# A change to a kernel

A Trainium2 kernel in raw Bass. Each change is traced through the code before it is run; then its result is given, and at the end why.

## The inputs

From the reference program:

~~~python
kernel_name = 'mk_prb_d2_jaxref_r8_e8c3ec'
~~~

The reference program's inputs, by name, type and shape:

~~~text
L0_attn_x: float32 [8, 512, 128]
L0_attn_W_qkv: float32 [384, 128]
L0_attn_W_o: float32 [128, 128]
L0_attn_log_gamma: float32 [16]
L0_ffn_Wqkv: float32 [6, 128, 3072]
L0_ffn_q_scale: float32 [6, 64]
L0_ffn_k_scale: float32 [6, 64]
L0_ffn_Wo: float32 [6, 1024, 128]
L0_ffn_ln_g: float32 [6, 128]
L0_ffn_ln_b: float32 [6, 128]
L0_ffn_W1: float32 [6, 128, 682]
L0_ffn_b1: float32 [6, 682]
L0_ffn_W2: float32 [6, 341, 128]
L0_ffn_b2: float32 [6, 128]
L1_attn_wq_w: float32 [128, 128]
L1_attn_wq_b: float32 [128]
L1_attn_wk_w: float32 [128, 128]
L1_attn_wk_b: float32 [128]
L1_attn_wv_w: float32 [128, 128]
L1_attn_wv_b: float32 [128]
L1_attn_wo_w: float32 [128, 128]
L1_attn_wo_b: float32 [128]
L1_ffn_W_fc: float32 [512, 128]
L1_ffn_ln_w: float32 [512]
L1_ffn_ln_b: float32 [512]
L1_ffn_W_proj: float32 [128, 512]
~~~

## The kernel

This version passes the check below. Parts that the changes do not touch are left out, as marked.

~~~python
import concourse.bass as bass
from concourse import mybir
from contextlib import ExitStack
import numpy as np
FP32 = mybir.dt.float32
BF16 = mybir.dt.bfloat16
F32R = mybir.dt.float32r
ALU = mybir.AluOpType
ACT = mybir.ActivationFunctionType
AX = mybir.AxisListType
D = 128
SEQS = 8
L = 512
TOK = SEQS * L
CH = 512
TILE = 128
TPS = L // TILE
HEADS = 16
DK = D // HEADS
SLOT = 32
SPLIT = 3
MROW = SPLIT * DK
QUADS = HEADS * SLOT // 128
LN_EPS = 1e-5
DEPTH = 6
DH = 64
INNER = HEADS * DH
PAIRS = HEADS // 2
WIN = 32
WPT = TILE // WIN
HID = 341
HT = 3
HW = [128, 128, HID - 256]
PAD = 64
SEQP = L + 1
# ... lines 36 to 40 left out
def stand_alone(engine, passed):
    engine.sem_inc(passed, 1)
def layernorm_stage(nc, ps, sem, tag, src, dst, ones, eps, src2=None):
    with ExitStack() as c:
        sq = c.enter_context(nc.sbuf_tensor(f"sq_{tag}", [128, TOK], FP32))
# ... lines 46 to 90 left out
def retention_stage(nc, ps, sem, w, xn, xr, eps):
    with ExitStack() as c:
        def sb(name, shape, dt=FP32):
            return c.enter_context(nc.sbuf_tensor(f"ret_{name}", shape, dt))
# ... lines 95 to 104 left out
        qt = sb("qt", [128, QUADS, L], F32R)
        kt = sb("kt", [128, QUADS, L], F32R)
# ... lines 107 to 111 left out
        at = sb("at", [128, 2, TPS, L])
# ... lines 113 to 123 left out
        proj_done = sem("ret_proj_done")
        qk_read = sem("ret_qk_read")
        qk_ready = sem("ret_qk_ready")
        ksq_done = sem("ret_ksq_done")
# ... lines 128 to 139 left out
        PY = ps[:, 6 * CH:7 * CH]
        PO = ps[:, 7 * CH:8 * CH]
        NQK = 2 * QUADS
        UNITS = NQK + 2 * TPS
        with nc.Block() as block:
# ... lines 145 to 154 left out
            def _(pool):
                nc.gpsimd.tensor_copy(xcur[:, :], xn(0)).then_inc(x_ready, 1)
                pool.wait_ge(power_ready, 1)
                nc.gpsimd.affine_select(out=decay[:, :, :], in_=decay[:, :, :], compare_op=ALU.is_ge, fill=0.0,
                                        base=0, pattern=[[0, HEADS], [1, L]],
# ... lines 160 to 164 left out
            def _(pe):
                def score(b, h):
                    g, r = h // 4, SLOT * (h % 4)
                    for j in range(TPS):
                        pe.wait_ge(weights_done, (b * HEADS + h) * TPS + (0 if h == 0 else j + 1 - TPS))
                        t0 = min(j * TILE, L - 2 * TILE)
                        nc.tensor.matmul(PS[j][:, 0:L - t0], kt[r:r + SLOT, g, j * TILE:(j + 1) * TILE],
                                         qt[r:r + SLOT, g, t0:L], start=True, stop=True).then_inc(scores_done, 1)
                def weigh(b, h):
# ... lines 174 to 176 left out
                    for j in range(TPS):
                        pe.wait_ge(weights_done, (b * HEADS + h) * TPS + (j + 1))
                        last = nc.tensor.matmul(PY[r:r + SLOT, j * TILE:L], vp[:, j, h * SLOT:(h + 1) * SLOT],
# ... lines 180 to 183 left out
                with pe.Fori(0, SEQS) as b:
# ... lines 185 to 212 left out
                    for g in range(QUADS):
                        last = nc.tensor.matmul(PO, wo[:, g, :], yt[:, g, :],
# ... lines 215 to 273 left out
            def _(act):
# ... lines 275 to 279 left out
                for h in range(HEADS):
                    last = nc.scalar.activation(decay[:, h, :], lag[:, :], ACT.Exp, scale=small[:, h:h + 1])
# ... lines 282 to 297 left out
def softmax_stage(nc, ps, sem, w, xn, xr, ident):
    with ExitStack() as c:
        def sb(name, shape, dt=FP32):
            return c.enter_context(nc.sbuf_tensor(f"sm_{name}", shape, dt))
        NP = 4 * QUADS
# ... lines 303 to 308 left out
        rope = sb("rope", [128, 4, L])
        bsel = sb("bsel", [128, 128])
        xcur = sb("xcur", [128, L])
        raw = sb("raw", [128, 2 * QUADS, L])
# ... lines 313 to 322 left out
        pool_passed = sem("sm_pool_passed")
        x_ready = sem("sm_x_ready")
        proj_done = sem("sm_proj_done")
# ... lines 326 to 332 left out
        q_ready = sem("sm_q_ready")
        keyed_done = sem("sm_keyed_done")
        exp_done = sem("sm_exp_done")
# ... lines 336 to 344 left out
        PY = ps[:, 6 * CH:7 * CH]
        PO = ps[:, 7 * CH:8 * CH]
        UNITS = NP + TPS
        with nc.Block() as block:
# ... lines 349 to 368 left out
            def _(pe):
# ... lines 370 to 385 left out
                def transposed_maxima(b, g):
# ... lines 387 to 391 left out
                    for i in range(TPS):
                        last = nc.tensor.transpose(PO[:, i * TILE:(i + 1) * TILE], nmax[:, g, i, :], ident[:, :])
# ... lines 394 to 407 left out
                def weigh(b, h):
# ... lines 409 to 411 left out
                    for j in range(TPS):
                        pe.wait_ge(exp_done, (b * HEADS + h) * TPS + (j + 1))
                        last = nc.tensor.matmul(PY[r:r + SLOT, :], vp[:, j, h * SLOT:(h + 1) * SLOT],
                                                pt[:, h % 2, j, :], start=(j == 0), stop=(j == TPS - 1))
                    last.then_inc(y_done, 1)
                pe.wait_ge(loaded, 144)
                pe.wait_ge(nmax_zero, 1)
                with pe.Fori(0, SEQS) as b:
                    pe.wait_ge(x_ready, b + 1)
                    for u in range(UNITS):
                        pe.wait_ge(proj_read, b * UNITS + max(u - 1, 0))
                        if u < NP:
                            g, kind = (u // 2) % QUADS, 2 * (u // (2 * QUADS)) + u % 2
                            nc.tensor.matmul(PQ[u % 2], wp[:, kind, g * 128:(g + 1) * 128], xcur[:, :],
                                             start=True, stop=True).then_inc(proj_done, 1)
                        else:
                            t = u - NP
                            nc.tensor.matmul(PQ[u % 2], xcur[:, t * TILE:(t + 1) * TILE], wv[:, :],
                                             start=True, stop=True).then_inc(proj_done, 1)
                    maxima(b, 0)
                    pe.wait_ge(proj_read, b * UNITS + UNITS)
# ... lines 433 to 444 left out
                    for g in range(QUADS):
                        pe.wait_ge(norm_done, b * QUADS + (g + 1))
                        last = nc.tensor.matmul(PO, wo[:, g, :], yt[:, g, :], start=(g == 0), stop=(g == QUADS - 1))
                    last.then_inc(out_done, 1)
            @block.vector
            def _(dve):
                dve.wait_ge(loaded, 144)
                dve.wait_ge(nmax_zero, 1)
                with dve.Fori(0, SEQS) as b:
                    def unite(i):
                        dve.wait_ge(hi_ready, b * 2 * QUADS + (i + 1))
                        nc.vector.scalar_tensor_tensor(qk[:, i, :], qk[:, i, :].bitcast(FP32),
                                                       split[:, i // QUADS, 0:1], part[:, i, :], ALU.mult,
                                                       ALU.add).then_inc(qk_ready, 1)
                    for u in range(UNITS):
                        dve.wait_ge(proj_done, b * UNITS + (u + 1))
                        if u < NP:
                            g, kind = (u // 2) % QUADS, 2 * (u // (2 * QUADS)) + u % 2
                            nc.vector.scalar_tensor_tensor((raw, part)[u % 2][:, u // 2, :], PQ[u % 2],
                                                           bp[:, kind, g:g + 1], rope[:, kind, :], ALU.add,
                                                           ALU.mult).then_inc(proj_read, 1)
                        else:
                            nc.vector.tensor_tensor(vp[:, u - NP, :], PQ[u % 2], bv[:, :],
                                                    ALU.add).then_inc(proj_read, 1)
                        if u >= 4 and u % 2 == 0:
                            unite((u - 4) // 2)
                    def take_maxima(g):
                        for i in range(TPS):
                            for r in range(4):
                                n = (g * TPS + i) * 4 + r
                                dve.wait_ge(scores_done, b * HEADS * TPS + (n + 1))
                                nc.vector.tensor_reduce(nmax[:, g, i, r * SLOT + MROW:r * SLOT + MROW + 1],
                                                        PS[r],
                                                        AX.X, ALU.max, negate=True).then_inc(max_done, 1)
                    take_maxima(0)
                    for g in range(QUADS):
# ... lines 481 to 483 left out
                        nc.vector.tensor_tensor(qk[:, g, :], qk[:, g, :].bitcast(FP32), PO,
                                                ALU.add).then_inc(q_ready, 1)
# ... lines 486 to 488 left out
                    for g in range(QUADS):
                        dve.wait_ge(rden_done, b * QUADS + (g + 1))
                        nc.vector.tensor_tensor(yt[:, g, :], yt[:, g, :], rden[:, g, :], ALU.mult).then_inc(norm_done, 1)
                    dve.wait_ge(out_done, b + 1)
                    nc.vector.scalar_tensor_tensor(xr(b), PO, bo[:, 0:1], xr(b), ALU.add, ALU.add).then_inc(out_read, 1)
            @block.scalar
            def _(act):
                act.wait_ge(loaded, 144)
                with act.Fori(0, SEQS) as b:
                    for i in range(2 * QUADS):
                        act.wait_ge(rot_ready, b * 2 * QUADS + (i + 1))
                        nc.scalar.activation(qk[:, i, :], raw[:, i, :], ACT.Copy)
                        nc.scalar.activation(part[:, i, :], raw[:, i, :], ACT.Copy,
                                             scale=split[:, i // QUADS, 1:2]).then_inc(hi_ready, 1)
                    for h in range(HEADS):
                        for j in range(TPS):
# ... lines 505 to 507 left out
                            nc.scalar.activation(pt[:, h % 2, j, :], PS[j], ACT.Exp).then_inc(exp_done, 1)
                        if h % 4 == 3:
                            g = h // 4
                            act.wait_ge(y_done, b * HEADS + (h + 1))
                            nc.scalar.activation(yt[:, g, :], PY, ACT.Copy).then_inc(y_read, 1)
def transformer_stage(nc, ps, sem, w, xa, xb, ones, eps, ident):
    with ExitStack() as c:
        def sb(name, shape, dt=FP32):
            return c.enter_context(nc.sbuf_tensor(f"tr_{name}", shape, dt))
        NQKV = TPS * SEQS + 1
        UNITS = 8
        QKV0 = 3 * INNER
# ... lines 520 to 527 left out
        qks = sb("qks", [128, 2, DH])
        base = sb("base", [128, 4, TPS, DH])
        rope = sb("rope", [128, 4, TPS, DH])
        identb = sb("identb", [128, 128], BF16)
        mask = sb("mask", [128, 2, PAIRS * 2 * WIN], BF16)
        half = sb("half", [128, 2 * HEADS])
        xs = sb("xs", [128, 2, WIN + TILE])
        va = sb("va", [128, 2, INNER])
# ... lines 536 to 541 stand in the diff
        kt = sb("kt", [128, 2, PAIRS, WIN + TILE])
        mx = sb("mx", [128, 2, PAIRS])
        nb = sb("nb", [128, 2, PAIRS])
        pw = sb("pw", [128, HEADS + 1, 2 * WIN])
        rs = sb("rs", [128, HEADS])
        rr = sb("rr", [128, HEADS])
        pt = sb("pt", [128, HEADS, TILE])
        on = sb("on", [128, INNER])
# ... lines 550 to 553 left out
        fsd = qm[:, :, :, :].rearrange("p a b c -> p (a b c)")
# ... lines 555 to 557 left out
        pool_passed = sem("tr_pool_passed")
        attn_loaded = sem("tr_attn_loaded")
        mlp_loaded = sem("tr_mlp_loaded")
        init_done = sem("tr_init_done")
        scales_done = sem("tr_scales_done")
        xs_ready = sem("tr_xs_ready")
        proj_done = sem("tr_proj_done")
# ... lines 565 to 571 stand in the diff
        norms_ready = sem("tr_norms_ready")
        k_ready = sem("tr_k_ready")
        turn_done = sem("tr_turn_done")
        turn_read = sem("tr_turn_read")
        kprev_done = sem("tr_kprev_done")
# ... lines 577 to 579 left out
        exp_done = sem("tr_exp_done")
# ... lines 581 to 585 left out
        xb_ready = sem("tr_xb_ready")
# ... lines 587 to 598 left out
        mlp_done = sem("tr_mlp_done")
        xa_ready = sem("tr_xa_ready")
        P2 = [ps[:, 0:CH], ps[:, CH:2 * CH]]
        PT = [ps[:, 2 * CH:3 * CH], ps[:, 3 * CH:4 * CH]]
# ... lines 603 to 608 stand in the diff
                       (b1[:, :], "tr_b1"), (b2[:, :], "tr_b2"), (lng[:, :], "tr_lng"), (lnb[:, :], "tr_lnb"))
        CONST_LOADS = 48
        ATTN_LOADS = 16 * (len(attn_weights) + 1)
        MLP_LOADS = 16 * len(mlp_weights)
        def tile_heads(ap):
            return ap.rearrange("p (h d) -> p h d", d=DH)
        with nc.Block() as block:
            @block.sync
            def _(sp):
                sp.dma_start(base[:, :, :, :], w["c_xpos"]).then_inc(const_loaded, 16)
                sp.dma_start(identb[:, :], w["c_identb"]).then_inc(const_loaded, 16)
                sp.dma_start(mask[:, :, :], w["c_mask"]).then_inc(const_loaded, 16)
                with sp.Fori(0, DEPTH) as l:
                    sp.wait_ge(xb_ready, l * 2 * SEQS)
                    for dst, name in attn_weights:
                        sp.dma_start(dst, w[name][bass.ds(l * 128, 128), :]).then_inc(attn_loaded, 16)
                    sp.dma_start(qks[:, :, :].rearrange("p a b -> p (a b)"),
                                 w["tr_qks"][bass.ds(l * 128, 128), :]).then_inc(attn_loaded, 16)
                    sp.wait_ge(xa_ready, l * SEQS)
                    for dst, name in mlp_weights:
# ... lines 629 to 713 stand in the diff
                                    r = slice(64 * e, 64 * e + 64)
                                    for wi in range(WPT):
                                        last = nc.tensor.matmul(
                                            PS[e][wi * WIN:(wi + 1) * WIN, hp * 2 * WIN:(hp + 1) * 2 * WIN],
                                            qt[r, hp, wi * WIN:(wi + 1) * WIN],
                                            kt[r, par, hp, wi * WIN:(wi + 2) * WIN],
                                            start=False, stop=(hp == PAIRS - 1), skip_group_check=True)
# ... lines 721 to 727 stand in the diff
                                for i in range(4):
                                    h = 4 * k + i
                                    last = nc.tensor.transpose(bank[:, i * 128:(i + 1) * 128],
                                                               pw[:, h:h + 2, :].rearrange("p a b -> p (a b)"),
                                                               ident[:, :])
                                last.then_inc(turn_done, 1)
                            pe.wait_ge(on_ready, n * 2)
# ... lines 735 to 741 stand in the diff
                                            r = slice(64 * up, 64 * up + 64)
                                            last = nc.tensor.matmul(
                                                PV[hh][wi * WIN:(wi + 1) * WIN, (h % 8) * DH:(h % 8 + 1) * DH],
                                                pt[r, (h - up) % HEADS, wi * WIN:(wi + 1) * WIN],
# ... lines 746 to 753 stand in the diff
                                    last = nc.tensor.transpose(bank[:, i * 128:(i + 1) * 128], on[:, a:a + 128],
# ... lines 755 to 761 stand in the diff
                                                        start=(hp == 0), stop=(hp == PAIRS - 1))
                            last.then_inc(wo_done, 1)
                    with pe.Fori(0, SEQS) as i:
                        pe.wait_ge(xf_ready, l * SEQS + (i + 1))
# ... lines 766 to 773 left out
                    stand_alone(pe, pe_passed)
                    with pe.Fori(0, SEQS // 2) as i2:
                        for par in range(2):
# ... lines 777 to 779 left out
                            for j in range(HT):
                                for kind in range(2):
                                    pe.wait_ge((gelu_done, hid_ready)[kind], ch * HT)
                                    at = (1 - kind) * HID + j * 128
                                    nc.tensor.matmul(ps[0:HW[j], (2 * j + kind) * CH:(2 * j + kind + 1) * CH],
                                                     w1[:, at:at + HW[j]], xf[:, bass.ds(i * CH, CH)],
                                                     start=True, stop=True).then_inc(hid_done, 1)
                            pe.wait_ge(xa_ready, ch - par)
                            for j in range(HT):
                                pe.wait_ge(hid_ready, ch * HT + (j + 1))
                                last = nc.tensor.matmul(PV[par], w2[0:HW[j], j, :], hb[0:HW[j], par, j, :],
                                                        start=(j == 0), stop=(j == HT - 1))
                            last.then_inc(mlp_done, 1)
            @block.vector
            def _(dve):
                def shift(par, b, t):
                    c0 = b * SEQP + (PAD + 1 + t * TILE - WIN)
# ... lines 797 to 826 stand in the diff
                    h = DH // 2
                    for s in range(2):
                        row = qks[:, s, :].unsqueeze(1)
                        nc.vector.tensor_tensor(rope[:, 2 * s, :, :], base[:, 2 * s, :, :],
                                                row.broadcast_to([128, TPS, DH]), ALU.mult)
                        nc.vector.tensor_tensor(rope[:, 2 * s + 1, :, 0:h], base[:, 2 * s + 1, :, 0:h],
                                                row[:, :, h:DH].broadcast_to([128, TPS, h]), ALU.mult)
                        last = nc.vector.tensor_tensor(rope[:, 2 * s + 1, :, h:DH], base[:, 2 * s + 1, :, h:DH],
                                                       row[:, :, 0:h].broadcast_to([128, TPS, h]), ALU.mult)
                    last.then_inc(scales_done, 1)
                    dve.wait_ge(scales_done, l + 1)
# ... lines 838 to 844 stand in the diff
                            seq = l * SEQS + b
                            n = seq * TPS + p
                            par = p % 2
                            dve.wait_ge(proj_done, q * UNITS)
                            shift(1 - par, b + (p + 1) // TPS, (p + 1) % TPS)
                            dve.wait_ge(scores_done, n + 1)
                            for e in range(2):
                                nc.vector.tensor_reduce(mx[:, e, :], PS[e].rearrange("p (h j) -> p h j", j=2 * WIN),
                                                        AX.X, ALU.max).then_inc(max_done, 1)
                            dve.wait_ge(max_done, n * 2 + 2)
                            dve.wait_ge(norms_ready, q + 1)
                            nc.vector.scalar_tensor_tensor(
                                nb[:, :, :], mx[:, :, :], -1.0,
                                rn[:, par, 0:HEADS].rearrange("p (h e) -> p e h", e=2), ALU.mult,
# ... lines 859 to 867 stand in the diff
                                nc.vector.tensor_tensor(
                                    tile_heads(on[:, hh * CH:(hh + 1) * CH]), tile_heads(PV[hh]),
                                    rr[:, hh * 8:(hh + 1) * 8].unsqueeze(2).broadcast_to([128, 8, DH]),
                                    ALU.mult).then_inc(on_ready, 1)
                        for k in range(2):
                            dve.wait_ge(wo_done, (l * SEQS + b) * 2 + (k + 1))
                            cols = bass.ds(b * SEQP + (PAD + 1 + k * (L // 2)), L // 2)
                            nc.vector.tensor_tensor(xb[:, cols], PT[k][:, 0:L // 2], xa[:, cols],
                                                    ALU.add).then_inc(xb_ready, 1)
                    dve.wait_ge(xb_ready, (l + 1) * 2 * SEQS)
                    stand_alone(dve, dve_passed)
# ... lines 879 to 890 left out
                    with dve.Fori(0, SEQS) as i:
                        dve.wait_ge(rstd_done, l * SEQS + (i + 1))
                        x = xf[:, bass.ds(i * CH, CH)]
                        nc.vector.tensor_tensor(x, x, fsd[:, bass.ds(i * CH, CH)], ALU.mult).then_inc(normed, 1)
                    with dve.Fori(0, SEQS // 2) as i2:
                        for par in range(2):
                            i = i2 * 2 + par
                            ch = l * SEQS + i
                            for j in range(HT):
# ... lines 900 to 902 left out
                                nc.vector.scalar_tensor_tensor(o, ps[0:HW[j], (2 * j + 1) * CH:(2 * j + 2) * CH],
                                                               b1[0:HW[j], j:j + 1], o, ALU.add,
                                                               ALU.mult).then_inc(hid_ready, 1)
                            dve.wait_ge(mlp_done, ch + 1)
                            cols = bass.ds(i * SEQP + (PAD + 1), L)
                            nc.vector.scalar_tensor_tensor(xa[:, cols], PV[par], b2[:, 0:1], xb[:, cols], ALU.add,
# ... lines 909 to 937 stand in the diff
                                    e, hp = hd % 2, hd // 2
                                    nc.scalar.activation(pw[:, hd, :], PS[e][:, hp * 2 * WIN:(hp + 1) * 2 * WIN],
# ... lines 940 to 953 stand in the diff
                    with act.Fori(0, SEQS) as i:
# ... lines 955 to 961 stand in the diff
                                             bias=eps[:, 0:1]).then_inc(std_done, 1)
                    act.wait_ge(mlp_loaded, (l + 1) * MLP_LOADS)
                    with act.Fori(0, SEQS) as i:
                        act.wait_ge(normed, l * SEQS + (i + 1))
# ... lines 966 to 976 left out
def mlp_stage(nc, ps, sem, w, xn, xr, xcat, ones4, eps):
    with ExitStack() as c:
        def sb(name, shape, dt=FP32):
            return c.enter_context(nc.sbuf_tensor(f"ml_{name}", shape, dt))
# ... lines 981 to 1009 left out
        def bank(k):
            return ps[:, k * CH:(k + 1) * CH]
        with nc.Block() as block:
# ... lines 1013 to 1023 left out
            def _(pe):
                pe.wait_ge(asum_done, 1)
                nc.tensor.matmul(bank(0)[:, 0:2], ones4[:, :], asum[:, :], start=True, stop=True).then_inc(gamma_done, 1)
                pe.wait_ge(w_ready, 1)
                with pe.Fori(0, SEQS) as i:
                    for j in range(MT):
                        pe.wait_ge(gelu_done, i * MT)
                        nc.tensor.matmul(bank(j), wf[:, j * 128:(j + 1) * 128], xn(i),
                                         start=True, stop=True).then_inc(hid_done, 1)
                with pe.Fori(0, SEQS // 2) as i2:
                    for par in range(2):
# ... lines 1035 to 1037 left out
                        for j in range(MT):
                            last = nc.tensor.matmul(bank(par), ones4[:, :], hid[:, j, bass.ds(i * CH, CH)],
                                                    start=(j == 0), stop=(j == MT - 1))
                        last.then_inc(mean_done, 1)
                        pe.wait_ge(std_done, i)
                        for j in range(MT):
                            pe.wait_ge(squared, i * MT + (j + 1))
                            last = nc.tensor.matmul(bank(2 + par), ones4[:, :], sq[:, par, j, :],
                                                    start=(j == 0), stop=(j == MT - 1))
                        last.then_inc(var_done, 1)
                        pe.wait_ge(out_read, i)
                        for j in range(MT):
                            pe.wait_ge(affine_done, i * MT + (j + 1))
                            last = nc.tensor.matmul(bank(4 + par), wp[:, j, :], hid[:, j, bass.ds(i * CH, CH)],
                                                    start=(j == 0), stop=(j == MT - 1))
                        last.then_inc(out_done, 1)
            @block.vector
            def _(dve):
# ... lines 1056 to 1073 left out
                with dve.Fori(0, SEQS // 2) as i2:
                    for par in range(2):
                        i = i2 * 2 + par
                        dve.wait_ge(mean_done, i + 1)
                        for j in range(MT):
                            h = hid[:, j, bass.ds(i * CH, CH)]
                            nc.vector.tensor_tensor(h, h, bank(par), ALU.subtract).then_inc(centered, 1)
# ... lines 1081 to 1083 left out
                        for j in range(MT):
                            h = hid[:, j, bass.ds(i * CH, CH)]
                            nc.vector.scalar_tensor_tensor(h, h, lnw[:, j:j + 1], sd[:, par, :], ALU.mult,
                                                           ALU.mult).then_inc(normed, 1)
# ... lines 1088 to 1109 left out
def program(nc, w, out):
    ctx = ExitStack()
    with ctx:
        def sem(name):
            return ctx.enter_context(nc.semaphore(name))
        def sb(name, shape, dt=FP32):
            return ctx.enter_context(nc.sbuf_tensor(name, shape, dt))
# ... lines 1117 to 1122 left out
        ident = sb("ident", [128, 128])
        ps = ctx.enter_context(nc.psum_tensor("ps", [128, 8 * CH], FP32))
# ... lines 1125 to 1150 left out
def constants():
# ... lines 1152 to 1160 left out
    first = seen & ((j >= WIN) | (np.arange(128) >= WIN)[:, None])
    m = np.stack([np.where(first, 0.0, -1e30), np.where(seen, 0.0, -1e30)], 1)
    t["c_mask"] = np.ascontiguousarray(np.tile(m, (1, 1, PAIRS))).astype(bf)
    half = np.arange(0, DH, 2, dtype=f)
# ... lines 1165 to 1175 left out
    hh = DK // 2
# ... lines 1177 to 1256 left out
~~~

## The check

Each version is built for the chip and then run in the instruction-level simulator with its race detector on. The run must end, and the outputs must be finite and agree with the reference within bounds. A version can fail by a data race, a semaphore race, a deadlock, NaN or inf, wrong values, a read of memory that it has not written, or a refusal by the build. The simulator fills memory that was never written with NaN and refuses most reads of bytes that still belong to an earlier tile. The race detector takes semaphore waits and drains, with what follows from them, as order. Queue order serves between TensorE's matmuls and transposes, except in the row-tile case below; on another engine it does not order a compute instruction's write after an earlier compute instruction's read, whatever the distance. It also counts as data races, when nothing orders them, two engines on one PSUM bank and 32-partition quadrant, reads included; two matmuls from different row tiles of one tiling mode into one bank and quadrant; and two Pool instructions in which different Q7 cores both read or both write the same 16 partitions, the cores being counted from each operand's start partition. A wait on an engine's compute instruction covers its earlier compute instructions. Most reads of SBUF or PSUM bytes last written under another tensor's name are refused, padding included.

## Change 1, to the kernel above

~~~diff
--- before.py
+++ after.py
@@ -536,6 +536,7 @@
         vb = sb("vb", [128, 2, INNER])
         qm = sb("qm", [128, 2, 4, CH])
         raw = sb("raw", [128, 4, CH])
+        sqr = sb("sqr", [128, 2, CH])
         ss = sb("ss", [128, 2 * HEADS])
         rn = sb("rn", [128, 2, 2 * HEADS])
         qt = sb("qt", [128, PAIRS, TILE])
@@ -565,7 +566,8 @@
         v_copied = sem("tr_v_copied")
         rot_done = sem("tr_rot_done")
         raw_ready = sem("tr_raw_ready")
-        sq_done = sem("tr_sq_done")
+        ksq_done = sem("tr_ksq_done")
+        qsq_done = sem("tr_qsq_done")
         ss_done = sem("tr_ss_done")
         pool_step = sem("tr_pool_step")
         q_ready = sem("tr_q_ready")
@@ -603,6 +605,7 @@
         PS = [ps[:, 4 * CH:5 * CH], ps[:, 5 * CH:6 * CH]]
         PV = [ps[:, 6 * CH:7 * CH], ps[:, 7 * CH:8 * CH]]
         TURNS = 10
+        LTURNS = TURNS * TPS * SEQS + 4
         MLPU = 2 * HT
         attn_weights = ((wqkv[:, :], "tr_wqkv"), (wo[:, :, :].rearrange("p a b -> p (a b)"), "tr_wo"))
         mlp_weights = ((w1[:, :], "tr_w1"), (w2[:, :, :].rearrange("p a b -> p (a b)"), "tr_w2"),
@@ -629,85 +632,100 @@
                         sp.dma_start(dst, w[name][bass.ds(l * 128, 128), :]).then_inc(mlp_loaded, 16)
             @block.gpsimd
             def _(pool):
+                def square_k(q, i):
+                    pool.wait_ge(raw_ready, q * 4 + (i + 1))
+                    if i == 0:
+                        pool.wait_ge(ss_done, q * 2)
+                    nc.gpsimd.tensor_tensor(sqr[:, i, :], raw[:, 2 + i, :], raw[:, 2 + i, :],
+                                            ALU.mult).then_inc(ksq_done, 1)
+                def inverse_norms(q, par, i):
+                    cols = slice(HEADS, 2 * HEADS) if i == 0 else slice(0, HEADS)
+                    pool.wait_ge(ss_done, q * 2 + (i + 1))
+                    stand_alone(pool, pool_passed)
+                    nc.gpsimd.tensor_scalar(ss[:, cols], ss[:, cols], 1e-24, None, ALU.max).then_inc(pool_step, 1)
+                    pool.wait_ge(pool_step, q * 5 + (2 + 2 * i))
+                    nc.gpsimd.tensor_tensor(rn[:, par, cols], ss[:, cols], half[:, cols],
+                                            ALU.pow).then_inc(pool_step, 1)
+                    pool.wait_ge(pool_step, q * 5 + (3 + 2 * i))
                 def finish(q, par):
-                    for u in range(4):
-                        pool.wait_ge(rot_done, q * 4 + (u + 1))
-                        nc.gpsimd.tensor_tensor(raw[:, u, :], raw[:, u, :], raw[:, u, :],
-                                                ALU.mult).then_inc(sq_done, 1)
+                    pool.wait_ge(rot_done, q * 4 + 2)
+                    nc.gpsimd.tensor_tensor(qm[:, 0, 2:4, :], qm[:, 0, 2:4, :], qm[:, 1, 2:4, :],
+                                            ALU.add).then_inc(pool_step, 1)
+                    inverse_norms(q, par, 0)
+                    k3 = qm[:, 0, 2:4, :].rearrange("p a (h d) -> p (a h) d", d=DH)
+                    nc.gpsimd.tensor_tensor(k3, k3, rn[:, par, HEADS:].unsqueeze(2).broadcast_to([128, HEADS, DH]),
+                                            ALU.mult).then_inc(k_ready, 1)
+                    pool.wait_ge(rot_done, q * 4 + 4)
                     nc.gpsimd.tensor_tensor(qm[:, 0, 0:2, :], qm[:, 0, 0:2, :], qm[:, 1, 0:2, :],
                                             ALU.add).then_inc(q_ready, 1)
-                    nc.gpsimd.tensor_tensor(qm[:, 0, 2:4, :], qm[:, 0, 2:4, :], qm[:, 1, 2:4, :],
-                                            ALU.add).then_inc(pool_step, 1)
-                    pool.wait_ge(ss_done, q * 2 + 2)
-                    stand_alone(pool, pool_passed)
-                    nc.gpsimd.tensor_scalar(ss[:, :], ss[:, :], 1e-24, None, ALU.max).then_inc(pool_step, 1)
-                    pool.wait_ge(pool_step, q * 3 + 2)
-                    nc.gpsimd.tensor_tensor(rn[:, par, :], ss[:, :], half[:, :], ALU.pow).then_inc(pool_step, 1)
-                    pool.wait_ge(pool_step, q * 3 + 3)
+                    inverse_norms(q, par, 1)
                     stand_alone(pool, pool_passed)
                     nc.gpsimd.tensor_scalar(rn[:, par, 0:HEADS], rn[:, par, 0:HEADS], 8.0, None,
                                             ALU.mult).then_inc(norms_ready, 1)
-                    k3 = qm[:, 0, 2:4, :].rearrange("p a (h d) -> p (a h) d", d=DH)
-                    nc.gpsimd.tensor_tensor(k3, k3, rn[:, par, HEADS:].unsqueeze(2).broadcast_to([128, HEADS, DH]),
-                                            ALU.mult).then_inc(k_ready, 1)
                 nc.gpsimd.memset(half[:, :], -0.5).then_inc(init_done, 1)
                 nc.gpsimd.memset(kt[:, :, :, :], 0.0).then_inc(init_done, 1)
                 pool.wait_ge(init_done, 2)
                 with pool.Fori(0, DEPTH) as l:
                     pool.wait_ge(exp_done, l * (HEADS * TPS * SEQS))
+                    square_k(l * NQKV, 0)
+                    square_k(l * NQKV, 1)
                     finish(l * NQKV, 0)
                     with pool.Fori(0, SEQS) as b:
                         for p in range(TPS):
                             q = l * NQKV + b * TPS + (p + 1)
-                            par = (p + 1) % 2
-                            pool.wait_ge(exp_done, ((l * SEQS + b) * TPS + p) * HEADS + 1)
+                            n = (l * SEQS + b) * TPS + p
+                            square_k(q, 0)
+                            pool.wait_ge(exp_done, n * HEADS + 1)
                             stand_alone(pool, pool_passed)
                             nc.gpsimd.tensor_copy(pw[:, HEADS, :], pw[:, 0, :]).then_inc(again_done, 1)
-                            pool.wait_ge(exp_done, ((l * SEQS + b) * TPS + p) * HEADS)
-                            finish(q, par)
+                            square_k(q, 1)
+                            finish(q, (p + 1) % 2)
             @block.tensor
             def _(pe):
                 def project(q, par):
                     pe.wait_ge(xs_ready, q * 2 + 2)
                     for u in range(UNITS):
                         if u == 0:
-                            pe.wait_ge(raw_ready, q * 4)
-                        elif 2 <= u < 6:
-                            pe.wait_ge(v_copied, q * 4 + (u - 1))
-                        elif u >= 6:
-                            pe.wait_ge(raw_ready, q * 4 + (u - 5))
-                        lhs = xs[:, par, 0:TILE] if u in (2, 3) else xs[:, par, WIN:WIN + TILE]
-                        at = 2 * INNER + (u % 2) * CH if u < 4 else (u - 4) * CH
+                            pe.wait_ge(v_copied, q * 4)
+                        elif u in (2, 3, 6, 7):
+                            pe.wait_ge(raw_ready, q * 4 + (u - 1 if u < 4 else u - 3))
+                        elif u >= 4:
+                            pe.wait_ge(v_copied, q * 4 + (u - 3))
+                        lhs = xs[:, par, 0:TILE] if u >= 6 else xs[:, par, WIN:WIN + TILE]
+                        at = (1, 2, 0, 2)[u // 2] * INNER + (u % 2) * CH
                         nc.tensor.matmul(P2[u % 2], lhs, wqkv[:, at:at + CH], start=True, stop=True).then_inc(proj_done, 1)
-                def turn(seq, p, k):
-                    if p == 0 and k < 2:
-                        pe.wait_ge(xb_ready, seq * 2)
+                def turn(base, k, after_wo=False):
+                    if after_wo is not False:
+                        pe.wait_ge(xb_ready, after_wo)
                     else:
-                        pe.wait_ge(turn_read, seq * (TPS * TURNS) + (p * TURNS + k - 1))
+                        pe.wait_ge(turn_read, base + (k - 1))
                     return PT[k % 2]
+                def turn_qk(q, base, first=False):
+                    for k in range(4):
+                        bank = PT[k % 2] if first and k < 2 else turn(base, k)
+                        pe.wait_ge((k_ready, q_ready)[k // 2], q + 1)
+                        for i in range(4):
+                            last = nc.tensor.transpose(bank[:, i * 128:(i + 1) * 128],
+                                                       qm[:, 0, (k + 2) % 4, i * 128:(i + 1) * 128], ident[:, :])
+                        last.then_inc(turn_done, 1)
                 with pe.Fori(0, DEPTH) as l:
                     pe.wait_ge(attn_loaded, (l + 1) * ATTN_LOADS)
                     project(l * NQKV, 0)
+                    turn_qk(l * NQKV, l * LTURNS, first=True)
                     with pe.Fori(0, SEQS) as b:
                         for p in range(TPS):
                             q = l * NQKV + b * TPS + p
                             seq = l * SEQS + b
                             n = seq * TPS + p
                             par = p % 2
-                            for k in range(4):
-                                bank = turn(seq, p, k)
-                                pe.wait_ge((q_ready, k_ready)[k // 2], q + 1)
-                                for i in range(4):
-                                    last = nc.tensor.transpose(bank[:, i * 128:(i + 1) * 128],
-                                                               qm[:, 0, k, i * 128:(i + 1) * 128], ident[:, :])
-                                last.then_inc(turn_done, 1)
+                            t0 = l * LTURNS + b * (TPS * TURNS) + (p * TURNS + 4)
                             pe.wait_ge(exp_done, n * HEADS)
                             pe.wait_ge(max_done, n * 2)
                             for e in range(2):
                                 nc.tensor.matmul(PS[e], identb[:, :], mask[:, min(p, 1), :], start=True, stop=False,
                                                  skip_group_check=True)
-                            pe.wait_ge(turn_read, seq * (TPS * TURNS) + (p * TURNS + 4))
-                            pe.wait_ge(kprev_done, n + 1)
+                            pe.wait_ge(turn_read, t0 - 2 if p else t0)
+                            pe.wait_ge(kprev_done, q + 1)
                             stand_alone(pe, pe_passed)
                             for hp in range(PAIRS):
                                 for e in range(2):
@@ -721,7 +739,7 @@
                             last.then_inc(scores_done, 1)
                             project(q + 1, 1 - par)
                             for k in range(4):
-                                bank = turn(seq, p, 4 + k)
+                                bank = turn(t0, k, seq * 2 if p == 0 and k < 2 else False)
                                 pe.wait_ge(exp_done, n * HEADS + min(4 * (k + 1) + 1, HEADS))
                                 if k == 3:
                                     pe.wait_ge(again_done, n + 1)
@@ -735,7 +753,7 @@
                             pe.wait_ge(v_copied, q * 4 + 4)
                             for up in range(2):
                                 for hh in range(2):
-                                    pe.wait_ge(turn_read, seq * (TPS * TURNS) + p * TURNS + (8 if up else 6 + 2 * hh))
+                                    pe.wait_ge(turn_read, t0 + (4 if up else 2 + 2 * hh))
                                     stand_alone(pe, pe_passed)
                                     for h in range(8 * hh, 8 * hh + 8):
                                         for wi in (2 * up, 2 * up + 1):
@@ -746,8 +764,9 @@
                                                 (vb, va)[wi % 2][r, par, h * DH:(h + 1) * DH], start=True, stop=True)
                                     if up:
                                         last.then_inc(pv_done, 1)
+                            turn_qk(q + 1, t0 + 4)
                             for k in range(2):
-                                bank = turn(seq, p, 8 + k)
+                                bank = turn(t0, 8 + k)
                                 pe.wait_ge(on_ready, n * 2 + (k + 1))
                                 for i in range(4):
                                     a = (4 * k + i) * 128
@@ -755,7 +774,7 @@
                                                                ident[:, :])
                                 last.then_inc(turn_done, 1)
                         for k in range(2):
-                            pe.wait_ge(turn_read, (l * SEQS + b) * (TPS * TURNS) + TPS * TURNS)
+                            pe.wait_ge(turn_read, l * LTURNS + b * (TPS * TURNS) + (TPS * TURNS + 4))
                             for hp in range(PAIRS):
                                 last = nc.tensor.matmul(PT[k][:, 0:L // 2], wo[:, hp, :],
                                                         ot[:, hp, k * (L // 2):(k + 1) * (L // 2)],
@@ -797,30 +816,39 @@
                     nc.vector.tensor_copy(xs[0:64, par, :], xa[0:64, bass.ds(c0, WIN + TILE)]).then_inc(xs_ready, 1)
                     nc.vector.tensor_copy(xs[64:128, par, :],
                                           xa[64:128, bass.ds(c0 - 1, WIN + TILE)]).then_inc(xs_ready, 1)
+                def copy_v(q, par, i):
+                    dve.wait_ge(proj_done, q * UNITS + (3, 4, 7, 8)[i])
+                    nc.vector.tensor_copy((va, vb)[i // 2][:, par, (i % 2) * CH:(i % 2 + 1) * CH],
+                                          P2[i % 2]).then_inc(v_copied, 1)
+                def rotate(q, p, i):
+                    u = (2, 3, 0, 1)[i]
+                    dve.wait_ge(raw_ready, q * 4 + (i + 1))
+                    src = tile_heads(raw[:, u, :])
+                    cos, sin = (rope[:, 2 * (u // 2) + s, p, :].unsqueeze(1) for s in range(2))
+                    nc.vector.tensor_tensor(tile_heads(qm[:, 0, u, :]), src, cos.broadcast_to([128, 8, DH]), ALU.mult)
+                    rot = tile_heads(qm[:, 1, u, :])
+                    h = DH // 2
+                    nc.vector.tensor_tensor(rot[:, :, 0:h], src[:, :, h:DH], sin[:, :, 0:h].broadcast_to([128, 8, h]),
+                                            ALU.mult)
+                    nc.vector.tensor_tensor(rot[:, :, h:DH], src[:, :, 0:h], sin[:, :, h:DH].broadcast_to([128, 8, h]),
+                                            ALU.mult).then_inc(rot_done, 1)
+                def sum_squares(q, i):
+                    cols = slice(HEADS, 2 * HEADS) if i == 0 else slice(0, HEADS)
+                    if i == 0:
+                        dve.wait_ge(norms_ready, q)
+                    dve.wait_ge((ksq_done, qsq_done)[i], q * 2 + 2)
+                    nc.vector.tensor_reduce(ss[:, cols], sqr[:, :, :].rearrange("p a (h d) -> p (a h) d", d=DH),
+                                            AX.X, ALU.add).then_inc(ss_done, 1)
                 def take(q, par, p):
-                    for u in range(4):
-                        dve.wait_ge(proj_done, q * UNITS + (u + 1))
-                        dst = (va, vb)[u // 2]
-                        nc.vector.tensor_copy(dst[:, par, (u % 2) * CH:(u % 2 + 1) * CH], P2[u % 2]).then_inc(v_copied, 1)
-                    for u in range(4):
-                        dve.wait_ge(raw_ready, q * 4 + (u + 1))
-                        src = tile_heads(raw[:, u, :])
-                        cos, sin = (rope[:, 2 * (u // 2) + s, p, :].unsqueeze(1) for s in range(2))
-                        nc.vector.tensor_tensor(tile_heads(qm[:, 0, u, :]), src,
-                                                cos.broadcast_to([128, 8, DH]), ALU.mult)
-                        rot = tile_heads(qm[:, 1, u, :])
-                        h = DH // 2
-                        nc.vector.tensor_tensor(rot[:, :, 0:h], src[:, :, h:DH],
-                                                sin[:, :, 0:h].broadcast_to([128, 8, h]), ALU.mult)
-                        nc.vector.tensor_tensor(rot[:, :, h:DH], src[:, :, 0:h],
-                                                sin[:, :, h:DH].broadcast_to([128, 8, h]), ALU.mult).then_inc(rot_done, 1)
-                def sum_squares(q):
-                    dve.wait_ge(norms_ready, q)
-                    for u in range(0, 4, 2):
-                        dve.wait_ge(sq_done, q * 4 + (u + 2))
-                        nc.vector.tensor_reduce(ss[:, u * 8:(u + 2) * 8],
-                                                raw[:, u:u + 2, :].rearrange("p a (h d) -> p (a h) d", d=DH),
-                                                AX.X, ALU.add).then_inc(ss_done, 1)
+                    rotate(q, p, 0)
+                    copy_v(q, par, 0)
+                    rotate(q, p, 1)
+                    copy_v(q, par, 1)
+                    sum_squares(q, 0)
+                    rotate(q, p, 2)
+                    copy_v(q, par, 2)
+                    copy_v(q, par, 3)
+                    rotate(q, p, 3)
                 dve.wait_ge(const_loaded, CONST_LOADS)
                 with dve.Fori(0, DEPTH) as l:
                     dve.wait_ge(attn_loaded, (l + 1) * ATTN_LOADS)
@@ -838,7 +866,7 @@
                     dve.wait_ge(xa_ready, l * SEQS)
                     shift(0, 0, 0)
                     take(l * NQKV, 0, 0)
-                    sum_squares(l * NQKV)
+                    sum_squares(l * NQKV, 1)
                     with dve.Fori(0, SEQS) as b:
                         for p in range(TPS):
                             q = l * NQKV + b * TPS + p
@@ -859,9 +887,9 @@
                                 ALU.mult).then_inc(bias_ready, 1)
                             dve.wait_ge(pv_done, n * 2)
                             take(q + 1, 1 - par, (p + 1) % TPS)
-                            sum_squares(q + 1)
                             dve.wait_ge(exp_done, n * HEADS + HEADS)
                             nc.vector.reciprocal(rr[:, :], rs[:, :]).then_inc(rsum_done, 1)
+                            sum_squares(q + 1, 1)
                             dve.wait_ge(rsum_done, n + 1)
                             for hh in range(2):
                                 dve.wait_ge(pv_done, n * 2 + (hh + 1))
@@ -909,29 +937,39 @@
                                                            ALU.add).then_inc(xa_ready, 1)
             @block.scalar
             def _(act):
-                def take_raw(q, u):
-                    act.wait_ge(ss_done, q * 2)
-                    act.wait_ge(proj_done, q * UNITS + (u + 5))
-                    nc.scalar.activation(raw[:, u, :], P2[u % 2], ACT.Copy).then_inc(raw_ready, 1)
+                def take_raw(q, i):
+                    if i == 0:
+                        act.wait_ge(rot_done, q * 4)
+                        act.wait_ge(ksq_done, q * 2)
+                    act.wait_ge(proj_done, q * UNITS + (1, 2, 5, 6)[i])
+                    nc.scalar.activation(raw[:, (2, 3, 0, 1)[i], :], P2[i % 2], ACT.Copy).then_inc(raw_ready, 1)
+                def square_q(q):
+                    act.wait_ge(ss_done, q * 2 + 1)
+                    for i in range(2):
+                        nc.scalar.activation(sqr[:, i, :], raw[:, i, :], ACT.Square).then_inc(qsq_done, 1)
+                def read_qk(par, base):
+                    nc.scalar.activation(kt[:, par, :, 0:WIN], kt[:, 1 - par, :, TILE:WIN + TILE],
+                                         ACT.Copy).then_inc(kprev_done, 1)
+                    for k in range(4):
+                        act.wait_ge(turn_done, base + (k + 1))
+                        src = PT[k % 2].rearrange("p (i t) -> p i t", t=TILE)
+                        o = 4 * (k % 2)
+                        dst = kt[:, par, o:o + 4, WIN:WIN + TILE] if k < 2 else qt[:, o:o + 4, :]
+                        nc.scalar.activation(dst, src, ACT.Copy).then_inc(turn_read, 1)
                 act.wait_ge(init_done, 2)
                 with act.Fori(0, DEPTH) as l:
                     for u in range(4):
                         take_raw(l * NQKV, u)
+                    square_q(l * NQKV)
+                    read_qk(0, l * LTURNS)
                     with act.Fori(0, SEQS) as b:
                         for p in range(TPS):
                             q = l * NQKV + b * TPS + p
                             seq = l * SEQS + b
                             n = seq * TPS + p
                             par = p % 2
-                            t0 = seq * (TPS * TURNS)
-                            nc.scalar.activation(kt[:, par, :, 0:WIN], kt[:, 1 - par, :, TILE:WIN + TILE],
-                                                 ACT.Copy).then_inc(kprev_done, 1)
-                            for k in range(4):
-                                act.wait_ge(turn_done, t0 + (p * TURNS + k + 1))
-                                src = PT[k % 2].rearrange("p (i t) -> p i t", t=TILE)
-                                o = 4 * (k % 2)
-                                dst = qt[:, o:o + 4, :] if k < 2 else kt[:, par, o:o + 4, WIN:WIN + TILE]
-                                nc.scalar.activation(dst, src, ACT.Copy).then_inc(turn_read, 1)
+                            t0 = l * LTURNS + b * (TPS * TURNS) + (p * TURNS + 4)
+                            take_raw(q + 1, 0)
                             act.wait_ge(bias_ready, n + 1)
                             for j in range(4):
                                 for hd in range(4 * j, 4 * j + 4):
@@ -940,14 +978,17 @@
                                                          ACT.Exp, bias=nb[:, e, hp:hp + 1],
                                                          scale=rn[:, par, hd:hd + 1],
                                                          accum_out=rs[:, hd:hd + 1]).then_inc(exp_done, 1)
-                                take_raw(q + 1, j)
+                                if j < 3:
+                                    take_raw(q + 1, j + 1)
                             for k in range(4):
-                                act.wait_ge(turn_done, t0 + (p * TURNS + k + 5))
+                                act.wait_ge(turn_done, t0 + (k + 1))
                                 nc.scalar.activation(pt[:, 4 * k:4 * k + 4, :],
                                                      PT[k % 2].rearrange("p (i t) -> p i t", t=TILE),
                                                      ACT.Copy).then_inc(turn_read, 1)
+                            square_q(q + 1)
+                            read_qk(1 - par, t0 + 4)
                             for k in range(2):
-                                act.wait_ge(turn_done, t0 + (p * TURNS + k + 9))
+                                act.wait_ge(turn_done, t0 + (k + 9))
                                 nc.scalar.activation(ot[:, 4 * k:4 * k + 4, p * TILE:(p + 1) * TILE],
                                                      PT[k % 2].rearrange("p (i t) -> p i t", t=TILE),
                                                      ACT.Copy).then_inc(turn_read, 1)
@@ -955,7 +996,6 @@
                         act.wait_ge(centered, l * SEQS + (i + 1))
                         nc.scalar.activation(fsq[:, bass.ds(i * CH, CH)], xf[:, bass.ds(i * CH, CH)],
                                              ACT.Square).then_inc(squared, 1)
-                    act.wait_ge(k_ready, (l + 1) * NQKV)
                     with act.Fori(0, SEQS) as i:
                         act.wait_ge(var_done, l * SEQS + (i + 1))
                         nc.scalar.activation(fsd[:, bass.ds(i * CH, CH)], ps[:, bass.ds(i * CH, CH)], ACT.Sqrt,
~~~

### Trace

1. The hunks in order.
 - Buffer `sqr` [128,2,512] FP32 is added.
 - `sq_done` becomes `ksq_done` and `qsq_done`.
 - `LTURNS = TURNS * TPS * SEQS + 4` is 324.
 - Pool: squares go from in-place `raw` to `sqr`. `finish` does K before Q, with five `pool_step` per q.
 - PE: the projection order becomes K, V(va), Q, V(vb). `turn` takes a base. Q/K transposes move to the end of the previous tile.
 - DVE: `rotate`, `copy_v` and `sum_squares(q, i)` interleave.
 - ACT: `take_raw` is reordered, `square_q` and `read_qk` are new, and the wait on `k_ready` before the `fsd` writes goes.

2. Projection. Columns are `(1, 2, 0, 2)[u // 2] * INNER`; `lhs` takes the shifted window only for u 6, 7, which feed `vb`. `take_raw` waits 1, 2, 5, 6 and `copy_v` waits 3, 4, 7, 8, each on bank `i % 2`, matching u. Bank reuse: u=2 and 3 wait raw_ready +1, +2; u=4, 5 wait v_copied +1, +2; u=6, 7 wait raw_ready +3, +4; u=0 waits `v_copied, q * 4`, covering both banks for u=1. Every read precedes the next write.

3. Pool counts. For q=0: add 1, max 2, wait 2, pow 3, wait 3, K multiply; later max 4, wait 4, pow 5, wait 5. `q*5 + (2 + 2*i)` and `(3 + 2*i)` agree. The K multiply reads the sum and the pow result under wait 3. `rn[:, 1-par]`, last read by tile n-1, is rewritten after `exp_done, n * HEADS + 1`, which covers the previous tile's exps.

4. Turn counts. Layer 0: the opening `turn_qk` gives 1..4, and t0=4 for b=0, p=0. Then pt 5..8, next Q/K 9..12, ot 13, 14; p=1 has t0=14. Its scores wait t0-2=12, exactly the Q/K copies. Output projection of b=0 waits 44=4+40. The layer ends at 324. With p==0 the first two turns wait `xb_ready`; the earlier wait on t0 covers the older ACT reads. `kprev_done` rises 33 times a layer and is awaited at q+1.

5. `qm` and `fsd`. Does dropping `k_ready` before the `fsd` writes expose `qm`? The last `read_qk` of the layer waits for its four turns. Those transposes waited for `k_ready` and `q_ready` of q=l*33+32, so every Pool and PE access is covered. For `rotate` of q+1, the DVE has waited `scores_done, n + 1`, issued after the transposes of q.

6. Could the moved transposes deadlock? At tile n, PE u=2 needs `take_raw(q+1,0)`, which stands before ACT's `bias_ready` wait; u=3 needs the j=0 exps, whose bias depends only on scores and on finish(q). DVE `sum_squares(q+1,0)` needs both K squares, the second after the pw copy, available after one exp. `square_q` follows ACT's pt copies and then frees `sum_squares(q+1,1)`. `turn_qk` needs k_ready and q_ready, neither of which depends on that second sum. No cycle appears, and the layer opening runs likewise.

7. `sqr` ownership. Pool writes it after `ss_done, q * 2`; DVE reads after ksq_done 2q+2; ACT overwrites after ss_done 2q+1; DVE reads after qsq_done 2q+2. All four handovers are waited, and each byte is written before its first read. SBUF/SBUF Pool multiply and ACT Square are legal operands. The buffer adds 4096 bytes per partition; the total cannot be formed from what is printed.

8. `raw` on ACT. `square_q` reads `raw[:, 0, :]` and `raw[:, 1, :]`, which `take_raw` i=2 and i=3 wrote on the same engine. Its only wait is `act.wait_ge(ss_done, q * 2 + 1)`. Does that wait cover raw_ready 4q+3 and 4q+4? The increment comes from DVE `sum_squares(q, 0)`, which in `take` stands before `rotate(q, p, 2)`, the first DVE wait on raw_ready 4q+3. It waits on `ksq_done`, whose Pool squares wait only for raw_ready 4q+1 and 4q+2. So ss_done 2q+1 says nothing about the Q copies.

9. Is there another path inside a tile? ACT first waits turn_done t0+1..t0+4. PE's k=3 transposes wait exp_done n*16+16, an exp issued after `take_raw(q+1, 3)`; a wait on an ACT instruction covers earlier ACT ones. So in the tile loop the read is ordered, through the pt turns rather than its own wait.

10. At the layer opening that path is absent:
 `for u in range(4): take_raw(l * NQKV, u)`
 `square_q(l * NQKV)`
 With l=0, q=0: i=2 writes raw[0] after proj_done 5, i=3 writes raw[1] after proj_done 6, then ss_done 1 is awaited and Square reads raw[0] and raw[1]. ss_done 1 can follow from raw_ready 2, proj_done 4 and ksq_done 2. No turn_done or exp_done wait stands between. PE u=6, 7 and DVE `rotate` do wait raw_ready 3 and 4, but ACT waits for nothing derived from them before Square.

11. Does queue order close it? The Trainium skill describes strict FIFO on ScalarE as queueing, while its VectorE page reports stale same-engine reads after a write, including a ScalarE accumulator output used as the next op's scale, between consecutive ops with no semaphore between them. The bias of the check agrees: only TensorE gets queue order. The printed code also waits on its own results (`scales_done`, `rsum_done`, `pool_step`). The write and the read are therefore unordered.

12. The reverse hazard: `take_raw(q+1, 2)` overwrites raw[0], which Square read for q. ACT has waited bias_ready n+1, which follows norms_ready q+1, ss_done 2q+2 and qsq_done 2q+2. Closed. raw[2] is guarded by rot_done and ksq_done.

13. `kt` and `qt`. `read_qk` for q+1 overwrites `qt` after bias_ready n+1, hence after scores n. Its read of the previous kt copy is covered by the same chain, since scores waited for those turn_reads. At l=0 `init_done` covers the zeros.

14. Forecast: the counters and handovers hold and no cycle was found. The one open pair is ACT's Copy into raw[0], raw[1] against ACT's Square at the layer opening, missing on every schedule and met at layer 0 before any tile. A data race is the expected first failure.

Verdict before the run: it fails with a data race (chance of passing: 8 in 100).

### Result

The version failed with a data race.

~~~text
RaceCondition: Single-core race (core 0)
READ(tr_raw) without proper synchronization with prior op WRITE(tr_raw) which is Activation instruction #261, but this READ is only synchronized with Activation instructions through #260.
Prior Instruction I-3971 : ACT Activation wait:S[tr_proj_done]>=R[Activation_tmp_3968] out=[dt.float32@tr_raw_set:[[2048, 128], [1, 512]]] in=[dt.float32@ps_set:[[4096, 128], [1, 512]], 0, 1, 0] func=ActivationFunctionType.Copy  update:S[tr_raw_ready]++1
Current Instruction I-3979 : ACT Activation wait:S[tr_ss_done]>=R[Activation_tmp_3976] out=[dt.float32@tr_sqr_set:[[1024, 128], [1, 512]]] in=[dt.float32@tr_raw_set:[[2048, 128], [1, 512]], 0, 1, 0] func=ActivationFunctionType.Square  update:S[tr_qsq_done]++1
~~~

## Why change 1 failed

Another version passed the same check. Against the failing version:

~~~diff
--- before.py
+++ after.py
@@ -946,6 +946,7 @@
                 def square_q(q):
                     act.wait_ge(ss_done, q * 2 + 1)
                     for i in range(2):
+                        act.wait_ge(raw_ready, q * 4 + (i + 3))
                         nc.scalar.activation(sqr[:, i, :], raw[:, i, :], ACT.Square).then_inc(qsq_done, 1)
                 def read_qk(par, base):
                     nc.scalar.activation(kt[:, par, :, 0:WIN], kt[:, 1 - par, :, TILE:WIN + TILE],
~~~

The faulting read is in `square_q`. Its only wait is `act.wait_ge(ss_done, q * 2 + 1)`, after which `nc.scalar.activation(sqr[:, i, :], raw[:, i, :], ACT.Square)` reads `raw[:, 0, :]` and `raw[:, 1, :]`. The same engine wrote these in `take_raw` i=2 and i=3.

That `ss_done` increment comes from `sum_squares(q, 0)`, which needs `ksq_done` at 2q+2, hence raw_ready only to 4q+2. It proves ACT finished through i=1, matching "only synchronized with Activation instructions through #260". Instruction #261 (I-3971) is then likely the i=2 copy, and I-3979, which carries the `ss_done` wait, the first Square. The two ids lie close together, with no exps between, so this is likely the layer opening: `take_raw` four times, then `square_q`.

The deciding rule is the check's: semaphore waits and drains count as order, and queue order serves only between TensorE instructions, so it does not order this ACT read after the earlier ACT write. The passing kernel squared on Pool after `rot_done`, which followed DVE's raw_ready wait.

The repair adds `act.wait_ge(raw_ready, q * 4 + (i + 3))`: 4q+3 for i=0, 4q+4 for i=1, exactly the writes read, so it cures the fault. Chip harm is unclear: the Trainium skill's VectorE page reports stale same-engine reads between consecutive instructions, but says one intervening DVE op removes them; here another ACT instruction intervenes. This pair on a chip was not run.

The trace in hindsight. Steps 8, 10 and 11 decided it: `ss_done` 2q+1 reaches back only to raw_ready 4q+2, no other ACT wait at the layer opening covers the Q copies, and ACT queue order does not count. The message's #260 against #261 agrees with that arithmetic.

The repaired version's pass settles, for the simulator, the turn counts, the deadlock question and the handovers of `sqr`, `qm` and `kt`. Step 7 left the space total open because it cannot be formed from the printed lines; the build accepted it. No second fault was named.

To carry over. When a reader is moved onto the engine that wrote its input, trace the awaited semaphore back to the last write it actually proves, at the loop's opening as well as inside it, since waits in the loop body may hide the missing one.
